# A change to a kernel

A Trainium2 kernel in Tile for eight cores. Each change is traced through the code before it is run; then its result is given, and at the end why.

## The inputs

From the reference program:

~~~python
kernel_name = 'mk_macaron_d1_jaxref_r8_874586'
~~~

The reference program's inputs, by name, type and shape, before any split over the cores:

~~~text
L0_attn_x: bfloat16 [1, 2048, 128]
L0_attn_w_kv_down: bfloat16 [128, 128]
L0_attn_w_kv_up: bfloat16 [128, 2048]
L0_attn_w_q: bfloat16 [128, 1024]
L0_attn_w_out: bfloat16 [1024, 128]
L0_ffn_rW: bfloat16 [128, 8]
L0_ffn_rb: bfloat16 [8]
L0_ffn_W1: bfloat16 [8, 128, 512]
L0_ffn_b1: bfloat16 [8, 512]
L0_ffn_W2: bfloat16 [8, 512, 128]
L0_ffn_b2: bfloat16 [8, 128]
L0_ffn_sW1: bfloat16 [2, 128, 512]
L0_ffn_sb1: bfloat16 [2, 512]
L0_ffn_sW2: bfloat16 [2, 512, 128]
L0_ffn_sb2: bfloat16 [2, 128]
~~~

## The kernel

This version passes the check below.

~~~python
import concourse.bass as bass
import concourse.tile as tile
from concourse import mybir
F32 = mybir.dt.float32
F16 = mybir.dt.float16
BF16 = mybir.dt.bfloat16
U32 = mybir.dt.uint32
I32 = mybir.dt.int32
ALU = mybir.AluOpType
ACT = mybir.ActivationFunctionType
AX = mybir.AxisListType
GROUPS = [list(range(8))]
LMIN, LMAX = 1e-35, 1e30
PAIRS = [(8, 9), (0, 1), (2, 3), (4, 5), (6, 7)]
def input_shard_spec():
    return {}
def kernel(tc, ins, outs):
    nc = tc.nc
    x_in = ins["L0_attn_x"]
    out = outs[0]
    cst = tc.alloc_tile_pool(name="cst", bufs=1)
    wrk = tc.alloc_tile_pool(name="wrk", bufs=2)
    big = tc.alloc_tile_pool(name="big", bufs=2, space=bass.MemoryType.PSUM)
    acc = tc.alloc_tile_pool(name="acc", bufs=4, space=bass.MemoryType.PSUM)
    def B(shape=(128, 1024), dt=F32):
        return big.tile(list(shape), dt, tag="b", name="b")
    def A(shape, dt=F32):
        return acc.tile(list(shape), dt, tag="a", name="a")
    sched = tc.manual_schedule(engines={mybir.EngineType.PE, mybir.EngineType.Activation, mybir.EngineType.DVE})
    sched.__enter__()
    ones32 = cst.tile([128, 128], F32, name="ones32")
    nc.gpsimd.memset(ones32[:], 1.0)
    id32 = cst.tile([128, 128], F32, name="id32")
    nc.gpsimd.affine_select(
        out=id32[:], in_=ones32[:], pattern=[[-1, 128]], compare_op=ALU.is_equal, fill=0.0, base=0, channel_multiplier=1
    )
    dm = cst.tile([128, 128], BF16, name="dm")
    nc.gpsimd.affine_select(
        out=dm[:], in_=id32[:], pattern=[[0, 128]], compare_op=ALU.not_equal, fill=-1.0, base=-127, channel_multiplier=1
    )
    nc.gpsimd.memset(dm[:, 127:128], 0.0)
    idp32 = cst.tile([128, 128], F32, name="idp32")
    nc.gpsimd.affine_select(
        out=idp32[:], in_=ones32[:], pattern=[[-1, 8], [-8, 16]], compare_op=ALU.is_equal, fill=0.0, base=0, channel_multiplier=1
    )
    iota = cst.tile([128, 8], F32, name="iota")
    nc.gpsimd.iota(iota[:], pattern=[[1, 8]], base=0, channel_multiplier=0, allow_small_or_imprecise_dtypes=True)
    pid = nc.sync.partition_id()
    x = cst.tile([128, 2, 128], BF16, name="x")
    xv = x_in.rearrange("o (h p r) c -> (o r) p h c", h=2, r=8, p=128)
    nc.sync.dma_start(out=x[:], in_=xv[bass.ds(pid, 1)].rearrange("o p h c -> (o p) h c"))
    W1 = cst.tile([128, 10, 512], BF16, name="W1")
    W1p = cst.tile([128, 10, 512], BF16, name="W1p")
    W2 = cst.tile([128, 10, 4, 128], BF16, name="W2")
    rW = cst.tile([128, 8], BF16, name="rW")
    rb = cst.tile([1, 8], BF16, name="rb")
    rWp = cst.tile([128, 8], F16, name="rWp")
    b2 = cst.tile([10, 128], BF16, name="b2")
    nc.scalar.dma_start(out=W1[:, 8:10, :], in_=ins["L0_ffn_sW1"].rearrange("e c h -> c e h"))
    nc.scalar.dma_start(out=rW[:], in_=ins["L0_ffn_rW"][:, :])
    nc.scalar.dma_start(out=rb[:], in_=ins["L0_ffn_rb"].rearrange("(o e) -> o e", o=1))
    def load1(p):
        a = PAIRS[p][0]
        nc.sync.dma_start(out=W1[:, a : a + 2, :], in_=ins["L0_ffn_W1"][a : a + 2].rearrange("e c h -> c e h"))
    def load2(p):
        a = PAIRS[p][0]
        w2 = ins["L0_ffn_W2"][a : a + 2] if a < 8 else ins["L0_ffn_sW2"]
        nc.sync.dma_start(out=W2[:, a : a + 2], in_=w2.rearrange("e (p k) d -> p e k d", k=4))
    for f, p in [(load1, 1), (load1, 2), (load2, 0), (load2, 1), (load1, 3), (load2, 2), (load1, 4), (load2, 3), (load2, 4)]:
        f(p)
    nc.gpsimd.dma_start(out=W1p[127:128, 8:10, :], in_=ins["L0_ffn_sb1"].rearrange("(o e) h -> o e h", o=1))
    nc.gpsimd.dma_start(out=W1p[127:128, 0:8, :], in_=ins["L0_ffn_b1"].rearrange("(o e) h -> o e h", o=1))
    nc.gpsimd.dma_start(out=b2[0:8, :], in_=ins["L0_ffn_b2"][:, :])
    nc.gpsimd.dma_start(out=b2[8:10, :], in_=ins["L0_ffn_sb2"][:, :])
    wd = cst.tile([128, 128], BF16, name="wd")
    nc.sync.dma_start(out=wd[:], in_=ins["L0_attn_w_kv_down"][:, :])
    wkv = cst.tile([128, 2, 128], BF16, name="wkv")
    for k in range(2):
        nc.sync.dma_start(out=wkv[:, k, :], in_=ins["L0_attn_w_kv_up"][:, bass.ds(pid * 128 + k * 1024, 128)])
    wq = cst.tile([128, 128], BF16, name="wq")
    nc.sync.dma_start(out=wq[:], in_=ins["L0_attn_w_q"][:, bass.ds(pid * 128, 128)])
    wo = cst.tile([128, 8, 128], BF16, name="wo")
    nc.sync.dma_start(out=wo[:], in_=ins["L0_attn_w_out"].rearrange("(r f) d -> f r d", f=128))
    warm = cst.tile([128, 512], BF16, name="warm")
    nc.vector.memset(warm[:], 0.0)
    tiny = cst.tile([1, 8], F32, name="tiny")
    nc.vector.memset(tiny[:], 0.0)
    nc.scalar.activation(tiny[:], tiny[:], ACT.Gelu)
    half = cst.tile([128, 2], F32, name="half")
    nc.vector.memset(half[:], -0.5)
    e127 = cst.tile([1, 128], BF16, name="e127")
    nc.vector.memset(e127[:], 0.0)
    nc.vector.memset(e127[:, 127:128], 1.0)
    def dummy(n):
        wp = A([128, 512])
        for i in range(n):
            nc.tensor.matmul(wp[:], lhsT=warm[:, 0:128], rhs=warm[:], start=True, stop=True)
    dummy(8)
    id16 = cst.tile([128, 128], F16, name="id16")
    nc.vector.tensor_copy(id16[:], id32[:])
    idb = cst.tile([128, 128], BF16, name="idb")
    nc.vector.tensor_copy(idb[:], id32[:])
    def fold(e, act):
        ps = A([128, 512])
        nc.tensor.matmul(ps[:], lhsT=dm[:], rhs=W1[:, e, :], start=True, stop=True)
        if act:
            nc.scalar.copy(W1p[0:127, e, :], ps[0:127, :])
        else:
            nc.vector.tensor_copy(W1p[0:127, e, :], ps[0:127, :])
    class St:
        pass
    def ln_new(n, nm):
        s = St()
        s.n, s.nm = n, nm
        s.st = wrk.tile([128, n, 6], F32, name="st" + nm)
        s.mv = wrk.tile([128, n, 2], F32, name="mv" + nm)
        s.rs = wrk.tile([128, n], F32, name="rs" + nm)
        s.xn = wrk.tile([128, n, 128], F16, name="xn" + nm)
        return s
    def ln1(s, src):
        s.src = src
        for t in range(s.n):
            nc.vector.bn_stats(s.st[:, t, :], src[t])
        for t in range(s.n):
            nc.vector.bn_aggr(s.mv[:, t, :], s.st[:, t, :])
        nc.vector.tensor_scalar(s.rs[:], s.mv[:, :, 1], 1e-5, None, ALU.add)
        s.pow = nc.gpsimd.tensor_tensor(s.rs[:], s.rs[:], half[:, 0 : s.n], op=ALU.pow)
    def ln2(s):
        for t in range(s.n):
            nc.vector.tensor_scalar(
                s.xn[:, t, :], s.src[t], s.mv[:, t, 0:1], s.rs[:, t : t + 1], ALU.subtract, ALU.mult
            )
    def ffn_new(n, nm):
        s = ln_new(n, nm)
        s.xT = wrk.tile([128, n, 128], F16, name="xT" + nm)
        s.wT = wrk.tile([10, n, 128], BF16, name="wT" + nm)
        s.w = wrk.tile([128, n, 8], F32, name="w" + nm)
        nc.vector.memset(s.xT[:], 1.0)
        nc.vector.memset(s.wT[:], 1.0)
        return s
    def ln3(s, pool=None):
        tp = (pool or A)([128, s.n, 128], F16)
        for t in range(s.n):
            nc.tensor.transpose(tp[:, t, :], s.xn[:, t, :], id16[:])
        nc.vector.tensor_copy(s.xT[0:127], tp[0:127])
    def route1(s):
        route1a(s)
        route1b(s)
    def route1a(s):
        n, nm = s.n, s.nm
        gp = A([128, n, 8])
        for t in range(n):
            nc.tensor.matmul(gp[:, t, :], lhsT=s.xT[:, t, :], rhs=rWp[:], start=True, stop=True)
        s.gp = gp
    def route1b(s, between=()):
        n, nm, gp = s.n, s.nm, s.gp
        g = wrk.tile([128, n, 8], F32, name="g" + nm)
        nc.vector.tensor_copy(g[:], gp[:])
        between = list(between)
        if between:
            between.pop(0)()
        m8 = wrk.tile([128, n, 8], F32, name="m8" + nm)
        ix = wrk.tile([128, n, 8], U32, name="ix" + nm)
        s.ixf = wrk.tile([128, n, 2], F32, name="ixf" + nm)
        s.d = wrk.tile([128, n], F32, name="d" + nm)
        for t in range(n):
            nc.vector.max(out=m8[:, t, :], in_=g[:, t, :])
        if between:
            between.pop(0)()
        nc.vector.tensor_tensor(s.d[:], m8[:, :, 0], m8[:, :, 1], op=ALU.subtract)
        for t in range(n):
            nc.vector.max_index(out=ix[:, t, :], in_max=m8[:, t, :], in_values=g[:, t, :])
        nc.vector.tensor_copy(s.ixf[:], ix[:, :, 0:2])
    def route2(s):
        nc.scalar.activation(s.d[:], s.d[:], ACT.Tanh, scale=0.5)
    def route3(s, between=None):
        n, nm = s.n, s.nm
        pp = wrk.tile([128, 2, n], F32, name="pp" + nm)
        w2 = wrk.tile([128, n, 8], F32, name="w2" + nm)
        nc.vector.tensor_scalar(pp[:, 0, :], s.d[:], 0.25, 0.25, ALU.mult, ALU.add)
        nc.vector.tensor_scalar(pp[:, 1, :], s.d[:], -0.25, 0.25, ALU.mult, ALU.add)
        for t in range(n):
            nc.vector.tensor_scalar(s.w[:, t, :], iota[:], s.ixf[:, t, 0:1], pp[:, 0, t : t + 1], ALU.is_equal, ALU.mult)
            nc.vector.tensor_scalar(w2[:, t, :], iota[:], s.ixf[:, t, 1:2], pp[:, 1, t : t + 1], ALU.is_equal, ALU.mult)
        if between:
            between()
        nc.vector.tensor_tensor(s.w[:], s.w[:], w2[:], op=ALU.add)
    def route4(s, act=False):
        tw = A([8, s.n, 128])
        for t in range(s.n):
            nc.tensor.transpose(tw[:, t, :], s.w[:, t, :], id32[:])
        if act:
            nc.scalar.activation(s.wT[0:8], tw[:], ACT.Copy, scale=4.0)
        else:
            nc.vector.tensor_scalar(s.wT[0:8], tw[:], 4.0, None, ALU.mult)
    def unit_h(s, t, pair, apart=""):
        hp = None if apart else B((128, 2, 4, 128))
        ht = wrk.tile([128, 2, 4, 128], BF16, name="ht", tag="ht", bufs=6)
        for j, e in enumerate(pair):
            h = (A([128, 4, 128])[:] if apart[j] == "A" else B((128, 2, 4, 128))[:, 0]) if apart else hp[:, j]
            for k in range(4):
                nc.tensor.matmul(
                    h[:, k, :],
                    lhsT=W1p[:, e, :].rearrange("c (p k) -> c k p", k=4)[:, k, :],
                    rhs=s.xT[:, t, :],
                    start=True,
                    stop=True,
                )
            if apart:
                nc.scalar.activation(ht[:, j], h, ACT.Gelu)
        if not apart:
            nc.scalar.activation(ht[:], hp[:], ACT.Gelu)
        return ht
    def unit_y(s, t, pair, ht, res, final=None, first=0, res2=None, join=True, late=None):
        shared = pair[0] >= 8
        y = A([128, 2, 128])
        for j, e in enumerate(pair):
            o = 0 if shared else j
            for k in range(4):
                nc.tensor.matmul(
                    y[:, o, :],
                    lhsT=ht[:, j, k, :],
                    rhs=W2[:, e, k, :],
                    start=(k == 0 and (j == 0 or not shared)),
                    stop=(k == 3 and not shared),
                )
        def bias():
            nc.tensor.matmul(y[:, 0, :], lhsT=s.wT[:, t, :], rhs=b2[:], start=False, stop=True)
        if late is not None:
            late.append(bias)
        elif shared:
            bias()
        def add(which=(0, 1)):
            if shared:
                nc.vector.scalar_tensor_tensor(
                    res, y[:, 0, :], 0.25, s.src[t] if pair == PAIRS[first] else res, op0=ALU.mult, op1=ALU.add
                )
            else:
                for j in (which,) if isinstance(which, int) else which:
                    e = pair[j]
                    if res2 is not None and j == 1:
                        if e == 1:
                            nc.vector.tensor_scalar(res2, y[:, 1, :], s.w[:, t, 1:2], None, ALU.mult)
                        else:
                            nc.vector.scalar_tensor_tensor(
                                res2, y[:, 1, :], s.w[:, t, e : e + 1], res2, op0=ALU.mult, op1=ALU.add
                            )
                        if e == 7 and join:
                            nc.vector.tensor_tensor(res if final is None else final, res, res2, op=ALU.add)
                        continue
                    dst = final if (final is not None and e == 7) else res
                    add = s.src[t] if e == PAIRS[first][0] else res
                    nc.vector.scalar_tensor_tensor(
                        dst, y[:, j, :], s.w[:, t, e : e + 1], add, op0=ALU.mult, op1=ALU.add
                    )
        return add
    x1 = cst.tile([128, 2, 128], F32, name="x1")
    xb = cst.tile([128, 2, 128], F32, name="xb")
    xs = cst.tile([128, 2, 128], F16, name="xs")
    xg = [cst.tile([128, 8, 128], F16, name=f"xg{h}") for h in range(2)]
    s1 = ffn_new(2, "1")
    fold(8, 1)
    fold(9, 1)
    ps = A([128, 8])
    nc.tensor.matmul(ps[:], lhsT=dm[:], rhs=rW[:], start=True, stop=False)
    nc.tensor.matmul(ps[:], lhsT=e127[:], rhs=rb[:], start=False, stop=True)
    fold(0, 1)
    fold(1, 1)
    ln1(s1, [x[:, 0, :], x[:, 1, :]])
    nc.vector.tensor_copy(rWp[:], ps[:])
    ln2(s1)
    ln3(s1)
    fold(2, 0)
    fold(3, 1)
    qz = [cst.tile([128, 2048], F16, name=f"qz{h}") for h in range(2)]
    kz = [cst.tile([128, 2048], F16, name=f"kz{h}") for h in range(2)]
    va = cst.tile([128, 16, 2, 65], BF16, name="va")
    onA = cst.tile([128, 128], BF16, name="onA")
    one1 = cst.tile([128, 128], BF16, name="one1")
    onB = cst.tile([128, 128], BF16, name="onB")
    cm = cst.tile([128, 2, 32], F16, name="cm")
    offs = cst.tile([128, 2], F32, name="offs")
    kl = cst.tile([128, 2, 32], F16, name="kl")
    with tc.issue_after(s1.pow.ins):
        for a, lo in ((0, 64), (1, 0)):
            nc.gpsimd.memset(kz[a][lo : lo + 64, :].bitcast(U32), 0)
            nc.gpsimd.memset(kz[a][lo : lo + 1, :].bitcast(U32), 0x3C003C00)
            nc.gpsimd.memset(qz[a][lo : lo + 64, :].bitcast(U32), 0)
        nc.gpsimd.memset(onA[:], 1.0 / 256.0)
        nc.gpsimd.memset(one1[:], 1.0)
        nc.gpsimd.memset(onB[:], 0.0)
        nc.gpsimd.memset(onB[0:32, :], 1.0 / 64.0)
        nc.gpsimd.memset(offs[:, 0:1], -8.0 * 28.0)
        nc.gpsimd.memset(offs[:, 1:2], 0.0)
        nc.gpsimd.memset(kl[:], 0.0)
        nc.gpsimd.memset(cm[:], 0.0)
        nc.gpsimd.affine_select(
            out=cm[:],
            in_=cm[:],
            pattern=[[0, 2], [-1, 32]],
            compare_op=ALU.is_ge,
            fill=-60000.0,
            base=0,
            channel_multiplier=1,
        )
        nc.gpsimd.memset(va[:, :, :, 64:65], 1.0)
    units = [(0, 0), (1, 0), (0, 1), (1, 1), (0, 2), (1, 2), (0, 3), (0, 4), (1, 3), (1, 4)]
    hts = {}
    def H1(t, p):
        hts[t, p] = unit_h(s1, t, PAIRS[p])
    def ym(t, p, late=None):
        return unit_y(s1, t, PAIRS[p], hts[t, p], x1[:, t, :], first=1 - t, res2=xb[:, t, :], late=late)
    def Y1(t, p):
        ym(t, p)()
    sa = [ln_new(1, f"a{h}") for h in range(2)]
    ROW = (64, 0)
    def gather2(h, norm=True):
        if norm:
            ln2(sa[h])
        tp = A([128, 128], F16)
        nc.tensor.transpose(tp[:], sa[h].xn[:, 0, :], id16[:])
        nc.vector.tensor_copy(xs[:, h, :], tp[:])
        with tc.collective(replica_groups=GROUPS, shared_outs=[xg[h][:]], sems=1) as cc:
            cc.remote_dma_broadcast_einops(xg[h][:], xs[:, h, :], remote_sem=cc.sems[0], repeat="R p f -> S p R f")
            cc.wait_inc(cc.sems[0], 16, acquire=[xg[h][:]])
    sh = {}
    def shift1():
        sp = A([128, 2, 128])
        nc.tensor.matmul(sp[:, 0, 0:32], lhsT=wkv16[:, 0, :], rhs=xs[:, 0, 0:32], start=True, stop=True)
        nc.tensor.matmul(sp[:, 1, :], lhsT=wq16[:], rhs=xs[:, 0, :], start=True, stop=True)
        sh["ql"] = ql = wrk.tile([128, 128], F16, name="ql")
        nc.vector.tensor_copy(kl[0:64, 0, :], sp[0:64, 0, 0:32])
        nc.vector.tensor_copy(kl[64:128, 1, :], sp[64:128, 0, 0:32])
        nc.vector.tensor_copy(ql[:], sp[:, 1, :])
    def shift2():
        klf = kl[:].rearrange("p a k -> p (a k)")
        sp = A([128, 2, 2, 32])
        nc.tensor.matmul(sp[:, 0], lhsT=sh["ql"][:], rhs=klf, start=True, stop=True)
        nc.tensor.matmul(sp[:, 1], lhsT=sh["ql"][:], rhs=klf, start=True, stop=False)
        nc.tensor.matmul(sp[:, 1], lhsT=id16[:], rhs=cm[:].rearrange("p a k -> p (a k)"), start=False, stop=True)
        rmx = wrk.tile([128, 2, 2], F32, name="rmx")
        nc.vector.tensor_reduce(rmx[:], sp[:], axis=AX.X, op=ALU.max)
        sm = wrk.tile([128, 2], BF16, name="sm")
        with nc.allow_low_precision(reason="the shift cancels in the softmax"):
            nc.vector.tensor_reduce(sm[:], rmx[:], axis=AX.X, op=ALU.add)
        sh["sm"] = sm
    def shift2b():
        sm = sh["sm"]
        cp = A([128, 2])
        nc.tensor.matmul(cp[:, 0:1], lhsT=onA[:], rhs=sm[:, 0:1], start=True, stop=True)
        nc.tensor.matmul(cp[:, 1:2], lhsT=onB[:], rhs=sm[:, 1:2], start=True, stop=True)
        cv = wrk.tile([128, 2], F32, name="cv")
        nc.vector.tensor_tensor(cv[:], offs[:], cp[:], op=ALU.subtract)
        for lo, hi, col in ((32, 512, 0), (0, 32, 1)):
            for a in range(2):
                r = ROW[a]
                nc.vector.tensor_scalar(
                    qz[a][r : r + 1, lo:hi], kz[a][r : r + 1, lo:hi], cv[r : r + 1, col : col + 1], None, ALU.mult
                )
        sh["cv"] = cv
    def shift3(j, heads=(0, 1), eng=nc.gpsimd):
        for a in heads:
            r = ROW[a]
            c = slice(j * 512, j * 512 + 512)
            last = eng.tensor_scalar(qz[a][r : r + 1, c], kz[a][r : r + 1, c], sh["cv"][r : r + 1, 0:1], None, ALU.mult)
        return last
    idp = cst.tile([128, 128], BF16, name="idp")
    nc.gpsimd.tensor_copy(idp[:], idp32[:])
    wq16 = cst.tile([128, 128], F16, name="wq16")
    wdT = cst.tile([128, 128], BF16, name="wdT")
    wkv16 = cst.tile([128, 2, 128], F16, name="wkv16")
    H1(0, 0)
    route1(s1)
    route2(s1)
    H1(1, 0)
    fold(4, 0)
    fold(5, 0)
    H1(0, 1)
    route3(s1)
    late = []
    y00 = ym(0, 0, late)
    H1(0, 2)
    fold(6, 0)
    fold(7, 1)
    y01 = ym(0, 1)
    H1(0, 3)
    y01()
    route4(s1)
    H1(0, 4)
    Y1(0, 2)
    late.pop()()
    y00()
    Y1(0, 3)
    Y1(0, 4)
    ln1(sa[0], [x1[:, 0, :]])
    ps = A([128, 128], BF16)
    nc.tensor.transpose(ps[:], wd[:], idb[:])
    nc.scalar.copy(wq16[:], wq[:])
    nc.scalar.copy(wdT[:], ps[:])
    H1(1, 1)
    ps = A([128, 256])
    nc.tensor.matmul(ps[:], lhsT=wdT[:], rhs=wkv[:], start=True, stop=True)
    nc.scalar.copy(wkv16[:], ps[:])
    H1(1, 2)
    y10 = ym(1, 0)
    y11 = ym(1, 1)
    H1(1, 3)
    y10()
    gather2(0)
    H1(1, 4)
    y11()
    y12 = ym(1, 2)
    shift1()
    y13 = ym(1, 3)
    y12()
    shift2()
    xf = [xg[h][:].rearrange("c r p -> c p r") for h in range(2)]
    def proj(w, dst, j, act, mid=None):
        ps = A([128, 512])
        nc.tensor.matmul(ps[:], lhsT=w, rhs=xf[j // 2][:, (j % 2) * 64 : (j % 2) * 64 + 64, :], start=True, stop=True)
        c = slice(j * 512, j * 512 + 512)
        for a, r in ((0, slice(0, 64)), (1, slice(64, 128))):
            (nc.scalar.copy if act[a] else nc.vector.tensor_copy)(dst[a][r, c], ps[r, :])
            if a == 0 and mid:
                mid()
    def kproj(j, act=(False, False), mid=None):
        proj(wkv16[:, 0, :], kz, j, act, mid)
    def qproj(j, act=(False, False)):
        proj(wq16[:], qz, j, act)
    xv16 = {}
    def vtok(j):
        xv16[j] = wrk.tile([128, 512], F16, name="xv16", bufs=4)
        return nc.gpsimd.tensor_copy(
            xv16[j][:].rearrange("c (p r) -> c p r", r=8), xf[j // 2][:, (j % 2) * 64 : (j % 2) * 64 + 64, :]
        )
    def vproj(j):
        vp = A([128, 512])
        for i in range(4):
            nc.tensor.matmul(
                vp[:, i * 128 : i * 128 + 128],
                lhsT=xv16[j][:, i * 128 : i * 128 + 128],
                rhs=wkv16[:, 1, :],
                start=True,
                stop=True,
            )
        nc.vector.tensor_copy(va[:, j * 4 : j * 4 + 4, :, 0:64], vp[:].rearrange("p (t a d) -> p t a d", t=4, a=2))
    ys = [cst.tile([128, 8, 128], BF16, name=f"ys{h}") for h in range(2)]
    yg = [cst.tile([128, 8, 128], BF16, name=f"yg{h}") for h in range(2)]
    def score(c, items):
        q0 = c * 512
        n = len(items)
        lo = max(0, items[0][0] - 4 * c) * 128
        o = lo if c != 1 and lo == 384 else 0
        s = B((128, 2, 512)) if n == 2 and not o else A([128, n, 512 - o])
        for i, (j, a) in enumerate(items):
            nc.tensor.matmul(
                s[:, i, lo - o : 512 - o], lhsT=kz[a][:, j * 128 : j * 128 + 128], rhs=qz[a][:, q0 + lo : q0 + 512], start=True, stop=True
            )
        p = wrk.tile([128, 2, 512], BF16, name="p", tag="p", bufs=8)
        nc.scalar.activation(p[:, 0:n, lo:512], s[:, 0:n, lo - o : 512 - o], ACT.Exp, scale=0.125)
        if items[0][0] >= 4 * c:
            sh["sel"] = nc.gpsimd.affine_select(
                out=p[:, :, lo : lo + 128],
                in_=p[:, :, lo : lo + 128],
                pattern=[[0, 2], [1, 128]],
                compare_op=ALU.is_ge,
                fill=0.0,
                base=0,
                channel_multiplier=-1,
            )
        return p
    def av(c, items, p, yp):
        for k, (j, a) in enumerate(items):
            for i in range(max(0, j - 4 * c), 4):
                nc.tensor.matmul(
                    yp[a][:, i, :],
                    lhsT=p[:, k, i * 128 : i * 128 + 128],
                    rhs=va[:, j, a, :],
                    start=(j == 0 and i == 0),
                    stop=False,
                    skip_group_check=True,
                )
    ls = cst.tile([128, 4, 2, 4], F32, name="ls")
    x1g = cst.tile([128, 8, 256], F32, name="x1g")
    def gather_x1():
        with tc.collective(replica_groups=GROUPS, shared_outs=[x1g[:]], sems=1) as cc:
            cc.remote_dma_broadcast_einops(
                x1g[:], x1[:].rearrange("p h c -> p (h c)"), remote_sem=cc.sems[0], repeat="R p f -> S p R f"
            )
            cc.wait_inc(cc.sems[0], 16, acquire=[x1g[:]])
    def check1():
        ok = wrk.tile([128, 32], F32, name="ok")
        l = ls[:].rearrange("p c a i -> p (c a i)")
        nc.vector.tensor_scalar(ok[:], l, LMIN, None, ALU.is_gt)
        nc.vector.scalar_tensor_tensor(ok[:], l, LMAX, ok[:], op0=ALU.is_lt, op1=ALU.mult)
        m = wrk.tile([128, 1], BF16, name="mok")
        nc.vector.tensor_reduce(m[:], ok[:], axis=AX.X, op=ALU.min)
        return m
    def check2(m):
        bad = A([128, 1])
        nc.tensor.matmul(bad[:], lhsT=one1[:], rhs=m[:], start=True, stop=True)
        nc.vector.tensor_scalar(fs[:, 0:1], bad[:], -1.0, 128.0, ALU.mult, ALU.add)
        with tc.collective(replica_groups=GROUPS, shared_outs=[fg[:]], sems=1) as cc:
            cc.remote_dma_broadcast_einops(fg[:], fs[:], remote_sem=cc.sems[0], repeat="R p f -> S p R f")
            cc.wait_inc(cc.sems[0], 16, acquire=[fg[:]])
    def finish1(c, a, yp, yn):
        rl = ls[:, c, a, :]
        nc.vector.reciprocal(rl, yp[:, :, 64])
        nc.vector.tensor_tensor(
            yn[:, :, a, :], yp[:, :, 0:64], rl.unsqueeze(2).to_broadcast([128, 4, 64]), op=ALU.mult
        )
    def finish2(c, yn, act=False):
        h = c // 2
        tp = A([128, 4, 128], BF16)
        for i in range(4):
            nc.tensor.transpose(tp[:, i, :], yn[:, i, :, :].rearrange("p a d -> p (a d)"), idp[:])
        o = (c % 2) * 64
        nc.vector.tensor_copy(
            ys[h][:, :, o : o + 64].rearrange("f s (i p) -> f i s p", i=4), tp[:].rearrange("f i (s p) -> f i s p", s=8)
        )
    def exchange(h):
        with tc.collective(replica_groups=GROUPS, shared_outs=[yg[h][:]], sems=1) as cc:
            cc.remote_dma_broadcast_einops(yg[h][:], ys[h][:], remote_sem=cc.sems[0], rearrange="R p S f -> S p R f")
            cc.wait_inc(cc.sems[0], 16, acquire=[yg[h][:]])
    x2 = cst.tile([128, 2, 128], F32, name="x2")
    x3 = cst.tile([128, 2, 128], F32, name="x3")
    xo = cst.tile([128, 2, 128], BF16, name="xo")
    fs = cst.tile([128, 2], BF16, name="fs")
    fg = cst.tile([128, 8, 2], BF16, name="fg")
    nc.gpsimd.memset(fs[:], 0.0)
    og = [cst.tile([128, 8, 128], BF16, name=f"og{h}") for h in range(2)]
    ov = out.rearrange("o (h p r) f -> (o h) p r f", h=2, r=8, p=128)
    def outproj1a():
        op = A([128, 128])
        nc.tensor.matmul(op[:], lhsT=id32[:], rhs=x1[:, 1, :], start=True, stop=False)
        return op
    def outproj1b(op):
        for r in range(8):
            nc.tensor.matmul(op[:], lhsT=yg[1][:, r, :], rhs=wo[:, r, :], start=False, stop=(r == 7))
    def outproj(h):
        op = A([128, 128])
        for r in range(8):
            nc.tensor.matmul(op[:], lhsT=yg[h][:, r, :], rhs=wo[:, r, :], start=(r == 0), stop=(r == 7))
        nc.vector.tensor_tensor(x2[:, h, :], x1[:, h, :], op[:], op=ALU.add)
    def emit_out(h):
        with tc.collective(replica_groups=GROUPS, shared_outs=[og[h][:]], sems=1) as cc:
            cc.remote_dma_broadcast_einops(og[h][:], xo[:, h, :], remote_sem=cc.sems[0], repeat="R p f -> S p R f")
            cc.wait_inc(cc.sems[0], 16, acquire=[og[h][:]])
        nc.sync.dma_start(out=ov[h], in_=og[h][:])
    sF = [None, None]
    def mk(h):
        sF[h] = ffn_new(1, f"2{h}")
    order = ["DDDD", "PPDDSDPDS", "PPSPDPSDPSDPSD", "PPSPPDPPDSPDSPDPPS"]
    steps = []
    for c in range(4):
        halves = [(j, a) for j in range(4 * c) for a in range(2)]
        if c == 3:
            halves[-3], halves[-2] = halves[-2], halves[-3]
        near = [[(j, 0), (j, 1)] for j in range(4 * c, 4 * c + 4)]
        if c < 2:
            near[2:] = near[:1:-1]
        for k in order[c]:
            if k == "D":
                steps.append((c, near.pop(0)))
            else:
                n = 2 if k == "P" else 1
                steps.append((c, halves[:n]))
                halves = halves[n:]
        assert not near and not halves
    def after(i, *fs):
        for f in fs:
            with tc.issue_after(i.ins):
                i = f()
    bg = {i: [] for i in range(len(steps) + 8)}
    def at(i, *fs):
        bg[i].extend(fs)
    at(0, lambda: vproj(0), lambda: y13())
    at(1, lambda: y14(), lambda: ln1(sa[1], [x1[:, 1, :]]))
    at(2, lambda: kproj(1), lambda: ln2(sa[1]), lambda: after(sa[1].pow, lambda: shift3(2, (0,))))
    at(6, lambda: gather2(1, False))
    at(8, lambda: vproj(1))
    at(8, lambda: shift3(2, (1,), nc.vector))
    at(10, lambda: qproj(2))
    at(12, lambda: after(sh["sel"], lambda: vtok(2), lambda: shift3(3), lambda: vtok(3)))
    at(14, lambda: kproj(2), lambda: gather_x1())
    at(16, lambda: vproj(2))
    at(20, lambda: exchange(0))
    at(22, lambda: mk(0), lambda: mk(1))
    at(21, lambda: qproj(3))
    at(28, lambda: kproj(3))
    at(30, lambda: vproj(3))
    at(34, lambda: outproj(0), lambda: ln1(sF[0], [x2[:, 0, :]]))
    at(36, lambda: ln2(sF[0]))
    at(37, lambda: ln3(sF[0]))
    at(38, lambda: route1(sF[0]))
    at(40, lambda: route2(sF[0]), lambda: route3(sF[0]))
    at(44, lambda: route4(sF[0]))
    vtok(0)
    vtok(1)
    kproj(0, (True, True))
    qproj(0, (False, True))
    nc.scalar.activation(tiny[:], tiny[:], ACT.Exp)
    shift2b()
    shift3(1)
    qproj(1)
    y14 = ym(1, 4)
    pend, fin = [], []
    emitted = [0]
    yps, yns, todo = {}, {}, {}
    def pop():
        c, items, p = pend.pop(0)
        if items[0] == (0, 0):
            yps[c] = [A([128, 4, 65]) for _ in range(2)]
            yns[c] = wrk.tile([128, 4, 2, 64], BF16, name="yn")
            todo[c] = [0, 1]
        av(c, items, p, yps[c])
        left = [it for s in pend + steps[emitted[0] :] if s[0] == c for it in s[1]]
        for a in list(todo[c]):
            if not any(it[1] == a for it in left):
                todo[c].remove(a)
                finish1(c, a, yps[c][a], yns[c])
        if left:
            return None
        return c, yns[c]
    def lag(c, items):
        if c == 0:
            return 4
        if items[0] == (0, 0):
            return 6 if c == 1 else 5
        return 4 if c > 1 and items[0][0] < 4 else 3
    def most(i):
        c = steps[i][0]
        left = sum(1 for s in steps[i:] if s[0] == c)
        return 2 if c < 2 or left <= 5 or len(pend) > 6 else 1
    for i, (c, items) in enumerate(steps):
        pend.append((c, items, score(c, items)))
        emitted[0] = i + 1
        while fin and fin[0][0] <= i:
            finish2(*fin.pop(0)[1])
        for f in bg[i]:
            f()
        n = 0
        while n < most(i) and len(pend) > lag(*pend[0][:2]):
            n += 1
            f = pop()
            if f:
                fin.append((i + 3, f))
    nc.scalar.activation(tiny[:], tiny[:], ACT.Gelu)
    ha = {}
    def H2(h, p, apart=""):
        ha[h, p] = unit_h(sF[h], 0, PAIRS[p], apart)
    def y2(h, p):
        return unit_y(sF[h], 0, PAIRS[p], ha[h, p], x3[:, h, :], xo[:, 0, 0:128] if h == 0 else None, first=h, res2=xb[:, h, :])
    dg = wrk.tile([128, 128], F16, name="dg")
    while len(pend) > 1:
        pop()
    H2(0, 0)
    f = pop()
    H2(0, 1)
    finish2(*f)
    exchange(1)
    op = outproj1a()
    H2(0, 2, "AA")
    m = check1()
    y00 = y2(0, 0)
    H2(0, 3)
    y00()
    outproj1b(op)
    f = sF[1]
    ln1(f, [op[:]])
    nc.vector.tensor_scalar(f.xn[:, 0, :], op[:], f.mv[:, 0, 0:1], None, ALU.subtract)
    f.src = [x2[:, 1, :]]
    check2(m)
    y01 = y2(0, 1)
    H2(0, 4)
    nc.scalar.copy(x2[:, 1, :], op[:])
    ya = y2(0, 2)
    nc.vector.tensor_scalar(dg[:], id16[:], f.rs[:, 0:1], None, ALU.mult)
    y01(0)
    tp = B([128, 128])
    nc.tensor.matmul(tp[:], lhsT=f.xn[:, 0, :], rhs=dg[:], start=True, stop=True)
    nc.vector.tensor_copy(f.xT[0:127, 0, :], tp[0:127, :])
    y3 = y2(0, 3)
    y01(1)
    ya()
    H2(1, 1, "AB")
    H2(1, 2)
    route1a(f)
    y3()
    fl = wrk.tile([1, 1], F32, name="fl")
    fli = wrk.tile([1, 1], I32, name="fli")
    route1b(
        f,
        (
            lambda: nc.vector.tensor_reduce(fl[:], fg[0:1, :, 0], axis=AX.X, op=ALU.max),
            lambda: nc.vector.tensor_copy(fli[:], fl[:]),
        ),
    )
    y4 = unit_y(sF[0], 0, PAIRS[4], ha[0, 4], x3[:, 0, :], first=0, res2=xb[:, 0, :], join=False)
    route2(f)
    H2(1, 3)
    y4()
    y11 = y2(1, 1)
    H2(1, 4)
    route3(f, lambda: nc.vector.tensor_tensor(xo[:, 0, :], x3[:, 0, :], xb[:, 0, :], op=ALU.add))
    emit_out(0)
    y11()
    y12 = y2(1, 2)
    H2(1, 0)
    y12()
    y2(1, 3)()
    y2(1, 4)()
    route4(f, True)
    ht = ha[1, 0]
    ya = A([128, 128])
    for j in range(2):
        for k in range(4):
            nc.tensor.matmul(ya[:], lhsT=ht[:, j, k, :], rhs=W2[:, 8 + j, k, :], start=(j == 0 and k == 0), stop=False)
    nc.tensor.matmul(ya[:], lhsT=sF[1].wT[:, 0, :], rhs=b2[:], start=False, stop=True)
    nc.vector.scalar_tensor_tensor(xo[:, 1, 0:128], ya[:], 0.25, x3[:, 1, :], op0=ALU.mult, op1=ALU.add)
    emit_out(1)
    sched.__exit__(None, None, None)
    flag = nc.values_load(fli[0:1, 0:1], min_val=0, max_val=128)
    with tc.If(flag > 0, preferred_fallthrough_block=False):
        slow = tc.alloc_tile_pool(name="slow", bufs=1)
        def T(shape, dt, name):
            return slow.tile(list(shape), dt, name=name)
        x32 = T([128, 2048], F32, "x32")
        for h in range(2):
            nc.vector.tensor_copy(x32[:, h * 1024 : h * 1024 + 1024], xg[h][:].rearrange("c r p -> c (r p)"))
        x2a = T([128, 16, 128], F32, "x2a")
        for h in range(2):
            nc.vector.tensor_copy(x2a[:, h * 8 : h * 8 + 8, :], x1g[:].rearrange("p r (h c) -> p r h c", h=2)[:, :, h, :])
        km = T([128, 2048], F32, "km")
        nc.gpsimd.iota(
            km[:], pattern=[[1024, 2], [1, 8], [8, 128]], base=0, channel_multiplier=-8, allow_small_or_imprecise_dtypes=True
        )
        thr = T([128, 16], F32, "thr")
        nc.gpsimd.iota(
            thr[:], pattern=[[1024, 2], [1, 8]], base=0, channel_multiplier=0, allow_small_or_imprecise_dtypes=True
        )
        wkh = T([128, 2, 64], BF16, "wkh")
        wqh = T([128, 64], BF16, "wqh")
        woh = T([64, 128], BF16, "woh")
        wk32 = T([128, 2, 64], F32, "wk32")
        wq32 = T([128, 64], F32, "wq32")
        kT = T([64, 2048], F32, "kT")
        qT = T([64, 2048], F32, "qT")
        v = T([128, 16, 64], BF16, "v")
        q1 = T([64, 128], F32, "q1")
        lim = T([128, 1], F32, "lim")
        sc = T([128, 2048], F32, "sc")
        mx = T([128, 1], F32, "mx")
        sl = T([128, 1], F32, "sl")
        p = T([128, 2048], BF16, "ps")
        pT = T([128, 16, 128], BF16, "pT")
        yn = T([128, 64], BF16, "yns")
        yT = T([64, 128], BF16, "yT")
        with tc.For_i(0, 16, 1) as h:
            wkv_up = ins["L0_attn_w_kv_up"]
            nc.sync.dma_start(out=wkh[:, 0, :], in_=wkv_up[:, bass.ds(h * 64, 64)])
            nc.sync.dma_start(out=wkh[:, 1, :], in_=wkv_up[:, bass.ds(h * 64 + 1024, 64)])
            nc.sync.dma_start(out=wqh[:], in_=ins["L0_attn_w_q"][:, bass.ds(h * 64, 64)])
            nc.sync.dma_start(out=woh[:], in_=ins["L0_attn_w_out"][bass.ds(h * 64, 64), :])
            ps = A([128, 128])
            nc.tensor.matmul(ps[:], lhsT=wdT[:], rhs=wkh[:].rearrange("p k d -> p (k d)"), start=True, stop=True)
            nc.vector.tensor_copy(wk32[:].rearrange("p k d -> p (k d)"), ps[:])
            nc.vector.tensor_copy(wq32[:], wqh[:])
            for j in range(4):
                c = slice(j * 512, j * 512 + 512)
                for w, dst in ((wk32[:, 0, :], kT), (wq32[:], qT)):
                    ps = A([64, 512])
                    nc.tensor.matmul(ps[:], lhsT=w, rhs=x32[:, c], start=True, stop=True)
                    nc.vector.tensor_copy(dst[:, c], ps[:])
            for j in range(2):
                ps = A([128, 8, 64])
                for i in range(8):
                    t = j * 8 + i
                    nc.tensor.matmul(
                        ps[:, i, :], lhsT=x32[:, t * 128 : t * 128 + 128], rhs=wk32[:, 1, :], start=True, stop=True
                    )
                nc.vector.tensor_copy(v[:, j * 8 : j * 8 + 8, :], ps[:])
            with tc.For_i(0, 16, 1) as t:
                nc.vector.tensor_copy(q1[:], qT[:, bass.ds(t * 128, 128)])
                nc.vector.tensor_copy(lim[:], thr[:, bass.ds(t, 1)])
                nc.vector.tensor_scalar(sc[:], km[:], lim[:], -1e30, ALU.is_gt, ALU.mult)
                for j in range(4):
                    c = slice(j * 512, j * 512 + 512)
                    ps = A([128, 512])
                    nc.tensor.matmul(ps[:], lhsT=q1[:], rhs=kT[:, c], start=True, stop=True)
                    nc.vector.tensor_tensor(sc[:, c], sc[:, c], ps[:], op=ALU.add)
                nc.vector.tensor_reduce(mx[:], sc[:], axis=AX.X, op=ALU.max)
                nc.vector.tensor_scalar(mx[:], mx[:], -0.125, None, ALU.mult)
                nc.scalar.activation(p[:], sc[:], ACT.Exp, scale=0.125, bias=mx[:])
                nc.vector.tensor_reduce(sl[:], p[:], axis=AX.X, op=ALU.add)
                nc.vector.reciprocal(sl[:], sl[:])
                for j in range(4):
                    ps = A([128, 4, 128], BF16)
                    for i in range(4):
                        k = (j * 4 + i) * 128
                        nc.tensor.transpose(ps[:, i, :], p[:, k : k + 128], idb[:])
                    nc.vector.tensor_copy(pT[:, j * 4 : j * 4 + 4, :], ps[:])
                ps = A([128, 64])
                for i in range(16):
                    nc.tensor.matmul(ps[:], lhsT=pT[:, i, :], rhs=v[:, i, :], start=(i == 0), stop=(i == 15))
                nc.vector.tensor_scalar(yn[:], ps[:], sl[:], None, ALU.mult)
                ps = A([64, 128], BF16)
                nc.tensor.transpose(ps[:], yn[:], idb[:])
                nc.vector.tensor_copy(yT[:], ps[:])
                ps = A([128, 1, 128])
                nc.tensor.matmul(ps[:, 0, :], lhsT=yT[:], rhs=woh[:], start=True, stop=True)
                nc.vector.tensor_tensor(x2a[:, bass.ds(t, 1), :], x2a[:, bass.ds(t, 1), :], ps[:], op=ALU.add)
        x2t = T([128, 1, 128], F32, "x2t")
        x3t = T([128, 128], F32, "x3t")
        oall = T([128, 16, 128], BF16, "oall")
        with tc.For_i(0, 16, 1) as t:
            nc.vector.tensor_copy(x2t[:], x2a[:, bass.ds(t, 1), :])
            f = ffn_new(1, "s")
            ln1(f, [x2t[:, 0, :]])
            ln2(f)
            ln3(f)
            route1(f)
            route2(f)
            route3(f)
            route4(f)
            for pair in PAIRS:
                unit_y(f, 0, pair, unit_h(f, 0, pair), x3t[:])()
            nc.vector.tensor_copy(oall[:, bass.ds(t, 1), :], x3t[:].rearrange("p (o c) -> p o c", o=1))
        for h in range(2):
            nc.sync.dma_start(out=ov[h], in_=oall[:, h * 8 : h * 8 + 8, :])
        slow.release()
    for p in (acc, big, wrk, cst):
        p.release()
~~~

## The check

Each version is built for the chip and then run in the instruction-level simulator with its race detector on. The run must end, and the outputs must be finite and agree with the reference within bounds. A version can fail by a data race, a semaphore race, a deadlock, NaN or inf, wrong values, a read of memory that it has not written, or a refusal by the build. The simulator fills memory that was never written with NaN and refuses most reads of bytes that still belong to an earlier tile. Tile gives a tile its slot at its first write; tiles of one tag take their slots in the order in which the code first writes them, while other ready work may be reordered; a deadlock over slots is found when the kernel is built.

## Change 1, to the kernel above

~~~diff
--- before.py
+++ after.py
@@ -66,7 +66,7 @@
         a = PAIRS[p][0]
         w2 = ins["L0_ffn_W2"][a : a + 2] if a < 8 else ins["L0_ffn_sW2"]
         nc.sync.dma_start(out=W2[:, a : a + 2], in_=w2.rearrange("e (p k) d -> p e k d", k=4))
-    for f, p in [(load1, 1), (load1, 2), (load2, 0), (load2, 1), (load1, 3), (load2, 2), (load1, 4), (load2, 3), (load2, 4)]:
+    for f, p in [(load1, 1), (load1, 2), (load1, 3), (load1, 4), (load2, 0), (load2, 1), (load2, 2), (load2, 3), (load2, 4)]:
         f(p)
     nc.gpsimd.dma_start(out=W1p[127:128, 8:10, :], in_=ins["L0_ffn_sb1"].rearrange("(o e) h -> o e h", o=1))
     nc.gpsimd.dma_start(out=W1p[127:128, 0:8, :], in_=ins["L0_ffn_b1"].rearrange("(o e) h -> o e h", o=1))
@@ -103,10 +103,8 @@
     def fold(e, act):
         ps = A([128, 512])
         nc.tensor.matmul(ps[:], lhsT=dm[:], rhs=W1[:, e, :], start=True, stop=True)
-        if act:
-            nc.scalar.copy(W1p[0:127, e, :], ps[0:127, :])
-        else:
-            nc.vector.tensor_copy(W1p[0:127, e, :], ps[0:127, :])
+        copy = (nc.vector.tensor_copy, nc.scalar.copy, nc.gpsimd.tensor_copy)[act]
+        return copy(W1p[0:127, e, :], ps[0:127, :])
     class St:
         pass
     def ln_new(n, nm):
@@ -281,11 +279,14 @@
     cm = cst.tile([128, 2, 32], F16, name="cm")
     offs = cst.tile([128, 2], F32, name="offs")
     kl = cst.tile([128, 2, 32], F16, name="kl")
+    def spare(a, lo):
+        nc.gpsimd.memset(kz[a][lo : lo + 64, :].bitcast(U32), 0)
+        nc.gpsimd.memset(kz[a][lo : lo + 1, :].bitcast(U32), 0x3C003C00)
+        nc.gpsimd.memset(qz[a][lo : lo + 64, :].bitcast(U32), 0)
     with tc.issue_after(s1.pow.ins):
-        for a, lo in ((0, 64), (1, 0)):
-            nc.gpsimd.memset(kz[a][lo : lo + 64, :].bitcast(U32), 0)
-            nc.gpsimd.memset(kz[a][lo : lo + 1, :].bitcast(U32), 0x3C003C00)
-            nc.gpsimd.memset(qz[a][lo : lo + 64, :].bitcast(U32), 0)
+        spare(0, 64)
+    def fills():
+        spare(1, 0)
         nc.gpsimd.memset(onA[:], 1.0 / 256.0)
         nc.gpsimd.memset(one1[:], 1.0)
         nc.gpsimd.memset(onB[:], 0.0)
@@ -304,7 +305,6 @@
             channel_multiplier=1,
         )
         nc.gpsimd.memset(va[:, :, :, 64:65], 1.0)
-    units = [(0, 0), (1, 0), (0, 1), (1, 1), (0, 2), (1, 2), (0, 3), (0, 4), (1, 3), (1, 4)]
     hts = {}
     def H1(t, p):
         hts[t, p] = unit_h(s1, t, PAIRS[p])
@@ -375,16 +375,18 @@
     H1(1, 0)
     fold(4, 0)
     fold(5, 0)
+    with tc.issue_after(s1.pow.ins):
+        f6 = fold(6, 2)
+    with tc.issue_after(f6.ins):
+        fills()
     H1(0, 1)
     route3(s1)
     late = []
     y00 = ym(0, 0, late)
     H1(0, 2)
-    fold(6, 0)
-    fold(7, 1)
-    y01 = ym(0, 1)
+    fold(7, 0)
     H1(0, 3)
-    y01()
+    Y1(0, 1)
     route4(s1)
     H1(0, 4)
     Y1(0, 2)
~~~

### Trace

1. The hunks, in order.
   - Load loop: the `load1`/`load2` order on the sync queue changes. Same nine transfers, into `W1` and `W2`.
   - `fold`: the branch becomes a tuple indexed by `act`: 0 is `nc.vector.tensor_copy`, 1 is `nc.scalar.copy`, 2 is `nc.gpsimd.tensor_copy`. It now returns the copy. It touches `ps`, tag "a" of pool `acc` (PSUM), and `W1p`.
   - Fill block: `spare(a, lo)` is split out. `spare(0, 64)` stays after `s1.pow`; the rest moves into `fills()`. `units` is removed.
   - FFN section: `f6 = fold(6, 2)` after `s1.pow`, then `fills()` after `f6.ins`. `fold(7, 1)` becomes `fold(7, 0)`, and `y01 = ym(0, 1)` with `y01()` becomes `Y1(0, 1)`.

2. Load order. The old list holds (load1,1), (load1,2), (load2,0), (load2,1), (load1,3), (load2,2), (load1,4), (load2,3), (load2,4). The new list holds load1 for 1 to 4 and load2 for 0 to 4. Both have four load1 and five load2, so nothing is lost. Pair 0 of `W1` (experts 8 and 9) still comes from `nc.scalar.dma_start(out=W1[:, 8:10, :], ...)`. Destinations are disjoint slices and Tile derives each wait from the tile accesses, so only arrival times move. This closes.

3. Does the tuple index pick the old engines? Old truth value 1 chose `nc.scalar.copy`, and index 1 is `nc.scalar.copy`. Old 0 chose `nc.vector.tensor_copy`, and index 0 is that. Calls `fold(8, 1)`, `fold(9, 1)`, `fold(0, 1)`, `fold(1, 1)`, `fold(2, 0)`, `fold(3, 1)`, `fold(4, 0)`, `fold(5, 0)` are unchanged in effect. `fold(7, 0)` now reads PSUM with the Vector engine and writes bf16 to SBUF, as `fold(4, 0)` does. Building the tuple only evaluates bound methods; nothing is emitted by it.

4. Operands of `fold(6, 2)`. The function is
   `ps = A([128, 512])`, and `A` is `acc.tile(list(shape), dt, tag="a", name="a")` with
   `acc = tc.alloc_tile_pool(name="acc", bufs=4, space=bass.MemoryType.PSUM)`.
   So `ps` lies in PSUM, 512 fp32 = 2048 bytes, one bank. The matmul writes it from `dm` and `W1[:, 6, :]`, which is legal. Then `copy` is index 2, so the call becomes `nc.gpsimd.tensor_copy(W1p[0:127, 6, :], ps[0:127, :])`. The source `ps[0:127, :]` is a PSUM operand on GpSimd.

5. Is that operand legal? The Trainium skill, on the page PSUM — Partial Sum Buffer, states that GpSimd has no PSUM read or write port and that a GpSimd op with a PSUM operand fails the back end's verifier. Could the call be routed elsewhere? It is `nc.gpsimd.tensor_copy`, an explicit engine, not `nc.any`; Tile's engine choice applies to `nc.any` only, and the code holds GpSimd out of `manual_schedule(engines={PE, Activation, DVE})`, which concerns order, not the engine of an instruction. Could the branch be dead? `f6 = fold(6, 2)` is straight-line code in `kernel`, executed once at trace time. Nothing in the printed lines places `ps` in SBUF. The passing kernel's own GpSimd calls give no counterexample: `nc.gpsimd.tensor_copy(idp[:], idp32[:])` reads `cst`, `vtok` reads `xg`, the `shift3` scaling reads `kz` and `sh["cv"]`, the `affine_select` on `p` reads `wrk`; all are SBUF. The suspicion stands: the instruction is not permitted and the refusal falls when the kernel is built.

6. The remaining places. `spare(0, 64)` writes `kz[0][64:128]`, a row of 0x3C00 at partition 64, and `qz[0][64:128]`. `fills()` calls `spare(1, 0)` for `kz[1][0:64]` and `qz[1][0:64]`. Together these match the old loop over (0, 64) and (1, 0). Every other memset of the old block (`onA`, `one1`, `onB`, `offs`, `kl`, `cm`, the `va` ones column) is either printed in `fills()` after `spare(1, 0)` or is unchanged context between the two hunks that follows its indentation.

7. Is `fills()` called before its first readers in the trace? It is called after `fold(5, 0)`. First readers: `shift1` writes `kl` halves, `shift2` reads `cm` and `kl`, `shift2b` reads `onA`, `onB`, `offs`, `kz`; `check2` reads `one1`; `av` reads `va`. All are called after `gather2(0)`, well below. The `idp` copy on GpSimd stands before `fills()` in the code and depends only on `idp32`. So no read precedes its write.

8. Slots of tag "a". `fold(6, 2)` takes a slot between those of `fold(5, 0)` and the tiles of `route4`/`ym`. The tag has four slots: the slot of `fold(6, 2)` is freed when the copy out of it ends. On GpSimd that copy would queue behind `s1.pow` and `spare(0, 64)`, and no later GpSimd work would hold the matmul, since `fills()` is issued after `f6`. No cycle appears: `s1.pow` depends on `ln1`, and `half` is set earlier. This is a matter of time only, and it is not reached if the build refuses the operand.

9. `tc.issue_after(s1.pow.ins)` around `fold(6, 2)` adds its edge only to instructions on the engine of `s1.pow`, GpSimd, so the PE matmul is not held. `f6.ins` needs `fold` to return an instruction; `return copy(...)` supplies it, in the same way as `s.pow = nc.gpsimd.tensor_tensor(...)` is used with `.ins`.

10. Experts 6 and 7 before use. `W1p[:, 6]` and `[:, 7]` are read by `H1(0, 4)`, pair (6, 7), and both folds precede it in code order. `Y1(0, 1)` after `H1(0, 3)` expands to `ym(0, 1)()`, so matmuls and adds still occur, on `hts[0, 1]` made by `H1(0, 1)`. `ht` has 6 buffers: live before `Y1(0, 1)` are (0,0), (1,0), (0,1), (0,2), (0,3), five tiles. This closes. In `add`, experts 0 and 1 for t=0 use `s.w` from `route3(s1)`, which precedes it. The order on `xb` and `x1` stays 0,1 then 2,3, as `Y1(0, 2)` follows.

11. Weighing. Ordering, slots and coverage of the fills all close. The one certain fault, on every schedule, is the GpSimd copy out of `ps`: a PSUM operand on an engine with no path to PSUM. It is met before anything runs, so the forecast is a refusal by the build.

Verdict before the run: the build refuses it (chance of passing: 2 in 100).

### Result

The version was refused by the build.

~~~text
ValueError: I-301 (InstTensorCopy): ins[0], tensor 'a_299', is in PSUM, which the Pool engine (nc.gpsimd) cannot read or write, and the compiler refuses it. Issue this instruction on nc.vector or nc.scalar, or give it a tensor in SBUF
~~~

## Trying a fix

Step 5 found this fault. In the message, `InstTensorCopy` I-301 is the `nc.gpsimd.tensor_copy` that `fold(6, 2)` selects, and `ins[0]`, `a_299`, is its `ps` from pool `acc`, which the Pool engine cannot read. The tuple's third entry can only repeat this, so it goes too.

~~~diff
--- before.py
+++ after.py
@@ -104,5 +104,5 @@
         ps = A([128, 512])
         nc.tensor.matmul(ps[:], lhsT=dm[:], rhs=W1[:, e, :], start=True, stop=True)
-        copy = (nc.vector.tensor_copy, nc.scalar.copy, nc.gpsimd.tensor_copy)[act]
+        copy = (nc.vector.tensor_copy, nc.scalar.copy)[act]
         return copy(W1p[0:127, e, :], ps[0:127, :])
     class St:
@@ -376,7 +376,6 @@
     fold(4, 0)
     fold(5, 0)
+    fold(6, 0)
     with tc.issue_after(s1.pow.ins):
-        f6 = fold(6, 2)
-    with tc.issue_after(f6.ins):
         fills()
     H1(0, 1)
~~~

Expert 6 is now copied out of PSUM by the Vector engine, as experts 4 and 5 are, and no other GpSimd call takes an `acc` or `big` tile. `fills()` hangs on `s1.pow`, a Pool instruction, as the old block did. The copy precedes `route3` on the Vector queue and waits only for its matmul, so the four slots of tag "a" still turn over. The remaining risk is a fault in the moved fills or loads that the build refusal hid. Chance of passing: 91 in 100.

The patched version passed the check.

The run confirms that with the copy of expert 6 on the Vector engine the build accepts the kernel and the check passes; the patched version was not run on a chip. The patch cures the fault for the check. It gives up the Pool copy of expert 6 and the edge from that copy to `fills()`, which now follows `s1.pow`. The new load order and the split fills stay, but no run tested either alone.

## Why change 1 failed

The rule is on the Trainium skill's page on PSUM: GpSimd can neither read nor write PSUM, and an operand there fails the build.

Before the change, the two-way branch in `fold` allowed only `nc.scalar.copy` or `nc.vector.tensor_copy`, and both engines can read PSUM.

On a chip. The build refuses this version, so no program exists and nothing reaches a chip.

The trace in hindsight. Steps 4 and 5 decided it and hold.

Step 10 is false in "live before `Y1(0, 1)` are (0,0), (1,0), (0,1), (0,2), (0,3), five tiles". `ym(0, 0, late)` has already issued the matmuls that read `hts[0, 0]`, and `late` holds back only the bias, so four still await a reader. Six buffers suffice either way.

Step 8's "queue behind `s1.pow` and `spare(0, 64)`" was partly a guess: the printed edge is to `s1.pow` only, and GpSimd is outside `manual_schedule`. The patched version passed with its slots of tag "a", but with the copy on the Vector engine; the Pool form of step 8 and the `f6.ins` of step 9 were never run.

To carry over. When a change moves an instruction to `nc.gpsimd`, or adds an engine choice to a helper, look up the pool of each operand: a tile from a PSUM pool rules GpSimd out, whatever the ordering.
